# A change to a kernel

A Trainium2 kernel in raw Bass. Each change is traced through the code before it is run; then its result is given, and at the end why.

## The inputs

The reference program's inputs, by name, type and shape:

~~~text
x: float32 [3125, 256]
src: int32 [50000]
dst: int32 [50000]
edge_type_8: int32 [50000]
edge_weight: float32 [50000]
L0_gnn_weight: float32 [256, 256]
L0_gnn_bias: float32 [256]
L1_gnn_weight: float32 [8, 256, 256]
L1_gnn_bias: float32 [256]
~~~

## The kernel

This version passes the check below. Parts that the changes do not touch are left out, as marked.

~~~python
import concourse.bass as bass
from concourse import mybir
from contextlib import ExitStack
def gnn_kernel(nc, x, src, dst, etype, ew, w0, b0, w1, b1, out):
    f32, i32 = mybir.dt.float32, mybir.dt.int32
    bf16, f16, f32r = mybir.dt.bfloat16, mybir.dt.float16, mybir.dt.float32r
    ALU = mybir.AluOpType
    ACT = mybir.ActivationFunctionType
    ds = bass.ds
    P = 128
    N, D = x.shape
    E = src.shape[0]
    R = w1.shape[0]
    KC = D // P
    NB = -(-N // P)
    NFULL = N // P
    NREST = N - NFULL * P
    NP = NB * P
    EP = 125
    EC = E // EP
    CH = 2
    CCS = (200, 200, 110, 135, 155)
    NS = len(CCS)
    CC = max(CCS)
    G = 5
    OFF = [sum(CCS[0 if s < CH else CH:s]) for s in range(NS)]
    TGS = [-(-EP * c // P) for c in CCS]
    TS = [tg + NB - 1 for tg in TGS]
    T, TG = max(TS), max(TGS)
    MS = [sum(TS[:s]) for s in range(NS + 1)]
    GS = [sum(TGS[:s]) for s in range(NS + 1)]
    FR = 4
    SR = FR * G
    LAG = 4
    AH = 5
    OR = 10
    RF = 4
    RING = 4
    RR = 32
    ENDING = 20
    assert EP * EC == E and sum(CCS[:CH]) == EC == sum(CCS[CH:])
    assert all(c % G == 0 and EP * c % P and tg % RF == 0 and t % LAG == 0 and P < t <= 2 * P and RR < tg < 256
               for c, tg, t in zip(CCS, TGS, TS))
    BEHIND = (0, 8, 3, 3, 3)
    def at_step(m, c):
        return c * (TS[m] - ENDING) // CCS[m + 1]
    def columns_at(m, t):
        return [c for c in range(CCS[m + 1]) if at_step(m, c) == t]
    def every(m):
        return 4 if TS[m] > 190 else 2
    def chain(m):
        return every(m) * NB
    def place_step(m, j):
        first, last = chain(m) + 24, TS[m] - ENDING + 2
        return first + j * (last - first) // (PAIRS - 1)
    TU = 5
    SG = 8
    HR = 2
    TAIL = 28
    G1 = R // 2
    CP = 130
    CQ = CCS[0] - CP
    FIRST = [b * 9 // 2 for b in range(NB)]
    MORE = 45
    assert CP % G == 0 and MORE % G == 0 and FIRST[-1] < CP and NB == TU * TU
    def last_apart(s):
        return s == NS - 1
    def begins(s, k):
        return EP * CCS[s] * k // (NB - 1 if last_apart(s) else NB)
    def ends(s, k):
        return TS[s] if k == NB - 1 else begins(s, k + 1) // P + k + 1
    ENDED = [ends(NS - 1, k) for k in range(NB)]
    READY = [ends(CH - 1, k) for k in range(NB)]
    NEED = [[t - min(k for k in range(NB) if t < ends(s, k)) for t in range(TS[s])] for s in range(NS)]
    assert all(0 <= b - a <= 1 for n in NEED for a, b in zip(n, n[1:])) and all(n[-1] == tg - 1 for n, tg in zip(NEED, TGS))
    RANK_UNIT = 32768
    Q = 32
    PARTS = ((0, RANK_UNIT), (Q, P), (2 * Q, 1))
    KP = 3 * Q
    OTHER = 2.0 ** 20
    PAIRS = (NB + 1) // 2
    XP = ((0, 6), (6, 12), (12, 18), (18, NFULL))
    HELD = 20
    NSF = (5, 5, 2, 2, 2)
    EPS = 1e-5
    KEY_LOW = 16
    table0 = nc.dram_tensor("table0", [NP, D], f32, kind="Internal").ap()
    table1 = nc.dram_tensor("table1", [R * NP, D], f32, kind="Internal").ap()
    tables = (table0, table1)
    scattered = nc.dram_tensor("scattered", [P * T, 2], f32, kind="Internal").ap()
    back_rows = scattered.rearrange("(p t) k -> p (t k)", p=P)
    def col0(s):
        return CP + sum(CCS[1:s]) if s else 0
    ctx = ExitStack()
    with ctx:
        def sb(name, shape, dt=f32):
            return ctx.enter_context(nc.sbuf_tensor(name, shape, dt))
        at = {}
        def sb_under(name, shape, dt=f32):
            at[name] = -(-nc.sbuf_base // 32) * 32
            return sb(name, shape, dt)
        def sb_over(under, name, shape, dt, off=0):
            return nc.alloc_sbuf_tensor_at(name, shape, dt, offset=at[under] + off)
        def sem(name):
            return ctx.enter_context(nc.semaphore(name))
# ... lines 106 to 114 left out
        part = sb("part", [P, 1])
        ident = sb("ident", [P, P])
        ones = sb("ones", [P, P])
        zeros16 = sb("zeros16", [P, 2 * T], bf16)
# ... lines 119 to 135 left out
        ew_part = [sb_under(f"ew_part{k}", [EP, EC]) for k in range(3)]
# ... lines 137 to 177 left out
        at_tile = [sb(f"at_tile{k}", [P, 2, TG]) for k in range(2)]
        idx_T = sb("idx_T", [P, 2, P])
# ... lines 180 to 182 left out
        idx = [sb(f"idx{k}", [P, T], i32) for k in range(2)]
# ... lines 184 to 186 left out
        before = sb_over("rows", "before", [P, P], f32, off=HELD * D * 4)
# ... lines 188 to 215 left out
        bank = [ctx.enter_context(nc.psum_tensor(f"bank{i}", [P, 512], f32)) for i in range(8)]
        SB = (0, 1, 6)
        RANK = bank[7]
        def bank_h0(k):
            return bank[(5, 3)[k % 2]][:, 0:D].rearrange("p (k n) -> p k n", k=KC)
        def bank_t0(k):
            return bank[(4, 2)[k % 2]][:, 0:D]
        def ring_of(s):
            return (oh_p0, oh_f0) if s < CH else (oh_p, oh_f)
        def sorted_field(s, k):
            return bank[SB[k // 2]][:, k % 2 * TS[s]:(k % 2 + 1) * TS[s]]
        transposed = bank[1][:, 0:D].rearrange("p (k n) -> p k n", k=KC)
        def steps_of(s, h):
            return min(P, TS[s] - h * P)
        def index_steps(s, h):
            return bank[SB[0]][0:steps_of(s, h), h * P:(h + 1) * P]
        def index_tiles(s):
            return bank[SB[0]][:, 2 * P:2 * P + TGS[s]]
        def ring_rows(s):
            return rows1 if s >= CH else rows0
        def table_bank(q):
            return bank[5 + q % 2]
        def totals(s):
            return RANK[0:KP, 0:CCS[s]]
        def place_bank(s, j):
            return (bank[2] if s == 0 and j % 2 else RANK)[0:EP, :]
        def column(k):
            return RANK[0:KP, 320 + k:321 + k]
        def message_bank(m, t):
            pair = t // 2 + (MS[m] - MS[CH] if m >= CH else 0) // 2
            return bank[2 + pair % (3 if m == 1 else 4)][:, t % 2 * D:(t % 2 + 1) * D]
        def message_ring(m, t):
            if m in (1, CH) and t < RING:
                return RING
            return 6 if m == 1 else 2 * RING
# ... lines 251 to 287 left out
        s_sorted = sem("s_sorted")
        s_index = sem("s_index")
        s_decoded = sem("s_decoded")
        s_stats = [sem(f"s_stats{i}") for i in range(2)]
# ... lines 292 to 298 left out
        s_wlo = sem("s_wlo")
        s_mm = [sem(f"s_mm{i}") for i in range(2)]
        s_staged = sem("s_staged")
        s_stored0 = [sem(f"s_stored0_{k}") for k in range(2)]
        s_stored1 = [sem(f"s_stored1_{u}") for u in range(SG)]
        s_bankfree = sem("s_bankfree")
        s_agg = sem("s_agg")
        s_recip = sem("s_recip")
        s_idxstep = sem("s_idxstep")
        s_idxturned = sem("s_idxturned")
        s_idxT = sem("s_idxT")
        s_idxtile = sem("s_idxtile")
        s_rows = [sem(f"s_rows{u}") for u in range(RR)]
        s_ohm = sem("s_ohm")
        s_msg = sem("s_msg")
        s_acc = sem("s_acc")
        s_final = sem("s_final")
        s_out = sem("s_out")
        block = ctx.enter_context(nc.Block())
        @block.sync
        def _(sp):
            def edges(a):
                return a.rearrange("(p c) -> p c", p=EP)
            sp.dma_start(dst_i[:, :], edges(dst)).then_inc(s_dst, 16)
            sp.dma_start(src_i[:, :], edges(src)).then_inc(s_edges, 16)
# ... lines 324 to 327 left out
            x_blocks = x[0:NFULL * P, :].rearrange("(b p) d -> p b d", p=P)
            for k, (lo, hi) in enumerate(XP):
                sp.dma_start(x_sb[:, lo:hi, :], x_blocks[:, lo:hi, :]).then_inc(s_xpart[k], 16)
            sp.dma_start(w0_sb[:, :, :], w0.rearrange("(k p) d -> p k d", p=P)).then_inc(s_w, 16)
            sp.dma_start(bias1[:, :], b1.partition_broadcast(P)).then_inc(s_bias, 16)
# ... lines 333 to 369 left out
        def _(pool):
            allow = dict(allow_small_or_imprecise_dtypes=True)
            nc.gpsimd.iota(iota_p[:, :], pattern=[[1, P]], base=0, channel_multiplier=0, **allow)
            nc.gpsimd.iota(part[:, :], pattern=[[0, 1]], base=0, channel_multiplier=1, **allow)
# ... lines 374 to 379 left out
            nc.gpsimd.iota(iota_g16[:, :, :], pattern=[[1, P], [0, G]], base=0, channel_multiplier=0,
                           **allow).then_inc(s_const, 1)
            pool.wait_ge(s_zeroed, 32)
            pool.wait_ge(s_pay, 1)
            pool.nop(nofuse=True)
            for c in range(CQ):
                pool.indirect_dma_start(
                    out=scattered[:, :], out_offset=bass.IndirectOffsetOnAxis(ap=place[:, c:c + 1], axis=0),
                    in_=pay[:, c, :], in_offset=None).then_inc(s_scat, 16)
            pool.wait_ge(s_scat, 16 * CQ)
            pool.wait_ge(s_h[0], 2)
            pool.dma_start(back[:, :, :].rearrange("p t k -> p (t k)"), back_rows).then_inc(s_back, 16)
            for k in range(2):
                pool.wait_ge(s_stored0[k], (NB + 1 - k) // 2 * 16)
            def gathers(s, table):
                pool.wait_ge(s_index, s + 1)
                for t in range(TGS[s]):
                    g = GS[s] + t
                    if t % RF == 0:
                        before_t, m = t + RF - 1 - RR, s
                        if before_t < 0 and s not in (0, CH):
                            before_t, m = before_t + TGS[s - 1], s - 1
                        if before_t >= 0:
                            pool.wait_ge(s_msg, MS[m] + min(TS[m] - 1, before_t + NB - 1) + 1)
                        pool.nop(nofuse=True)
                    pool.indirect_dma_start(
                        out=ring_rows(s)[:, g % RR, :], out_offset=None, in_=table[:, :],
                        in_offset=bass.IndirectOffsetOnAxis(ap=idx[s % 2][:, t:t + 1], axis=0),
                    ).then_inc(s_rows[g % RR], 16)
            for s in range(CH):
                gathers(s, table0)
            for q in range(NB * G1 - SG, NB * G1):
                pool.wait_ge(s_stored1[q % SG], 16 * (q // SG + 1))
            for s in range(CH, NS):
                gathers(s, table1)
        @block.scalar
        def _(act):
# ... lines 417 to 420 left out
            def mean(b):
                nc.scalar.activation(x1_sb[:, b, :], x_sb[:, b, :], ACT.Identity, scale=-1.0 / D,
                                     accum_out=st_mean[:, b:b + 1]).then_inc(s_stats[0], 1)
            def deviation(b):
                nc.scalar.activation(x1_sb[:, b, :], x_sb[:, b, :], ACT.Square, bias=st_mean[:, b:b + 1],
                                     accum_out=st_sq[:, b:b + 1]).then_inc(s_stats[0], 1)
# ... lines 427 to 429 left out
            deviation(NFULL)
            for k, (lo, hi) in enumerate(XP):
                act.wait_ge(s_xpart[k], 16)
                for b in range(lo, hi):
                    mean(b)
                act.wait_ge(s_stats[0], 2 + lo + hi)
                for b in range(lo, hi):
                    deviation(b)
            act.wait_ge(s_stats[0], 2 * NB)
            nc.scalar.activation(st_std[:, :], st_sq[:, :], ACT.Sqrt, bias=eps_t[:, 0:1],
                                 scale=1.0 / D).then_inc(s_std[0], 1)
            def scaled_fields(s, group, r, cols):
                act.wait_ge(s_ohp, group + (col0(s) // G + 1))
                if s == 0:
                    fields = ((4, ew_part[2]),) if cols >= MORE else ((3, ew_part[1]), (4, ew_part[2]))
                elif s < CH:
                    fields = ((2, ew_part[0]), (3, ew_part[1]), (4, ew_part[2]))
                else:
                    fields = ((0, hi32[s % 2]), (1, lo32[s % 2]))
                places, into = ring_of(s)
                for v in range(G):
                    for k, f in fields:
                        last = nc.scalar.activation(into[k][:, r, :, v], places[:, r, :, v], ACT.Copy,
                                                    scale=f[:, cols + v:cols + v + 1])
                    last.then_inc(s_fieldready, 1)
            act.wait_ge(s_norm[0], 1)
            act.wait_ge(s_ewpart, 1)
            def table0_part(c):
                for b in range(NB):
                    k = b % TU
                    if c == FIRST[b]:
                        if b >= TU:
                            act.wait_ge(s_tp[0], b - TU + 1)
                        nc.scalar.activation(h0[:, k, :], x_sb[:, b, :], ACT.Relu, bias=shift[:, b:b + 1],
                                             scale=rstd[:, b:b + 1]).then_inc(s_h[0], 1)
                    if c == FIRST[b] + 11:
                        act.wait_ge(s_tp[0], b + 1)
                        if b >= TU:
                            act.wait_ge(s_mm[0], b - TU + 1)
                        nc.scalar.activation(hT0[:, k, :, :], bank_h0(b), ACT.Copy).then_inc(s_hT[0], 1)
                    if c == FIRST[b] + 24:
                        act.wait_ge(s_mm[0], b + 1)
                        if b > 1:
                            act.wait_ge(s_stored0[b % 2], b // 2 * 16)
                        nc.scalar.activation(stage0[:, b % 2, :], bank_t0(b), ACT.Copy).then_inc(s_staged, 1)
            for c in range(FIRST[-1] + 25):
                if c < CP and c % G == 0:
                    scaled_fields(0, c // G, c // G % FR, c)
                table0_part(c)
            def sort_group(s, c):
                scaled_fields(s, c // G, c // G % FR, c + (OFF[s] if s < CH else 0))
            def phase(m):
                for c in range(0, CCS[m + 1], G):
                    sort_group(m + 1, c)
            phase(0)
            act.wait_ge(s_w, 16 * (1 + KC))
            for k in range(KC):
                nc.scalar.activation(w1_hi[:, k, :, :], w1_sb[:, k, :, :], ACT.Copy).then_inc(s_whi, 1)
            x1_flat = x1_sb[:, :, :].rearrange("p b d -> p (b d)")
            def table_part(t):
                for k in range(NB):
                    if t == READY[k] + 6:
                        act.wait_ge(s_stats[1], k + 1)
                        nc.scalar.activation(st_std[:, k:k + 1], mv[:, k, 1:2], ACT.Sqrt,
                                             bias=eps_t[:, 0:1]).then_inc(s_std[1], 1)
                    if t == READY[k] + 10:
                        _, (off,) = nc.values_load_multi_w_load_instructions(
                            ready_off[0:1, k:k + 1], engines=[mybir.EngineType.Activation], min_val=0,
                            max_val=(NB - 1) * D,
                            skip_runtime_bounds_check_because="ready_off holds block numbers times D")
                        act.wait_ge(s_norm[1], k + 1)
                        if k >= HR:
                            act.wait_ge(s_tp[1], k + 1 - HR)
                        nc.scalar.activation(h_ring[:, k % HR, :], x1_flat[:, ds(off, D)], ACT.Relu,
                                             bias=shift[:, k:k + 1], scale=rstd[:, k:k + 1]).then_inc(s_h[1], 1)
                    if t == READY[k] + 15:
                        act.wait_ge(s_tp[1], k + 1)
                        if k >= HR:
                            act.wait_ge(s_mm[1], (k + 1 - HR) * G1)
                        nc.scalar.activation(hT_hi[:, k % HR, :, :], transposed, ACT.Copy).then_inc(s_hT[1], 1)
                    for g in range(G1):
                        if t == READY[k] + 21 + 2 * g:
                            q = k * G1 + g
                            act.wait_ge(s_mm[1], q + 1)
                            if q >= SG:
                                act.wait_ge(s_stored1[q % SG], 16 * (q // SG))
                            nc.scalar.activation(stage1[:, q % SG, :], table_bank(q)[:, :],
                                                 ACT.Copy).then_inc(s_bankfree, 1)
# ... lines 518 to 530 left out
        def _(dve):
            steps = [0]
            def step(ins):
                steps[0] += 1
                ins.then_inc(s_dve, 1)
                dve.wait_ge(s_dve, steps[0])
            V = nc.vector
            dve.sem_inc(s_acc, 1)
# ... lines 539 to 552 left out
            def chunk(a, s):
                return a[:, OFF[s]:OFF[s] + CCS[s]]
            def own(a, s):
                return a[:, 0:CCS[s]]
            def buckets(s):
                node = dst_i if s < CH else src_i
                step(V.tensor_scalar(own(tmp_i, s), chunk(node, s), 7, None, ALU.logical_shift_right))
                step(V.tensor_copy(own(bucket, s), own(tmp_i, s)))
            def keys(s):
                node, other = (dst_i, src_i) if s < CH else (src_i, dst_i)
                hi, lo = (hi16, lo16) if s < CH else (hi32, lo32)
                as_i = own(tmp_i, s)
                as_f, key_lo, key_hi, row_f = (own(a, s) for a in scratch)
                step(V.tensor_scalar(as_i, chunk(node, s), P - 1, None, ALU.bitwise_and))
                step(V.tensor_copy(key_lo, as_i))
                step(V.tensor_copy(row_f, chunk(other, s)))
                if s >= CH:
                    step(V.tensor_copy(as_f, chunk(type_i, s)))
                    step(V.scalar_tensor_tensor(row_f, as_f, float(NP), row_f, ALU.mult, ALU.add))
                step(V.tensor_copy(as_i, row_f))
                step(V.tensor_scalar(as_i, as_i, 4, None, ALU.logical_shift_right))
                step(V.tensor_copy(key_hi, as_i))
                step(V.scalar_tensor_tensor(as_f, key_hi, -float(KEY_LOW), row_f, ALU.mult, ALU.add))
                step(V.tensor_scalar(own(hi[s % 2], s), key_hi, 1.0, None, ALU.add))
                step(V.scalar_tensor_tensor(own(lo[s % 2], s), as_f, float(P), key_lo, ALU.mult, ALU.add))
            def first_half(s):
                return pos_acc[:, 0:CCS[s]]
            def both_halves(s):
                return pos_acc[:, 0:2 * CCS[s]]
            def masks(s, b):
                V.tensor_scalar(mask[:, b * CCS[s]:(b + 1) * CCS[s]], own(bucket, s), iota_p[0:EP, b:b + 1], None,
                                ALU.is_equal).then_inc(s_mask, 1)
            def count_ahead(s, piece=None):
                if piece in (None, 0):
                    dve.wait_ge(s_total, s + 1)
                    step(V.tensor_copy(own(in_column, s), totals(s)))
                if piece in (None, 1):
                    step(V.tensor_tensor_scan(own(ahead, s), own(in_column, s), own(in_column, s), 0.0, ALU.add, ALU.max))
            def counts(s):
                return ahead[0:NB, CCS[s] - 1:CCS[s]]
# ... lines 593 to 606 left out
            def take_places(s, j):
                dve.wait_ge(s_places, j + (s * PAIRS + 1))
                dve.wait_ge(s_min, j + s * PAIRS)
                acc = first_half(s) if j == PAIRS - 1 else both_halves(s)
                V.tensor_tensor(acc, acc, place_bank(s, j)[:, 0:CCS[s] if j == PAIRS - 1 else 2 * CCS[s]],
                                ALU.min).then_inc(s_min, 1)
            def block_edges(s, piece=None):
                count_ahead(s, piece)
                if piece in (None, 2):
                    V.tensor_scalar(diag[:, :], ident_q[:, :], counts(s), None, ALU.mult).then_inc(s_diag, 1)
            def rank_chain(s, u):
                if 1 <= u <= 3:
                    block_edges(s, u - 1)
                if u == 5:
                    order_keys(s, 0)
                if u == 8:
                    order_keys(s, 1)
                if 12 <= u <= 17:
                    begin_blocks(s, u - 12)
                if u in (21, 22):
                    step_tiles(s, u - 21)
# ... lines 628 to 663 left out
            def step_tiles(s, piece=None):
                k, n_steps = s % 3, TS[s]
                if piece in (None, 0):
                    dve.wait_ge(s_tilerow, s + 1)
                    V.tensor_scalar(tile_off[k][:, 0:n_steps], RANK[0:1, 0:n_steps], -float(D), float((NB - 1) * D), ALU.mult, ALU.min)
                    V.tensor_tensor(step_tile[:, 0:n_steps], iota_t16[0:1, 0:n_steps], RANK[0:1, T:T + n_steps], ALU.add)
                    for h in range(2):
                        n = steps_of(s, h)
                        last = V.tensor_scalar(tile_col[0:n, h:h + 1], RANK[0:n, 2 * T + h:2 * T + h + 1], part[0:n, 0:1],
                                               float(h * P), ALU.add, ALU.add)
                    if s in (CH - 1, NS - 1):
                        row, off = (done_row, done_off) if s == NS - 1 else (ready_row, ready_off)
                        V.tensor_scalar(row[:, :], RANK[0:1, 448:448 + NB], float(P), None, ALU.mult)
                        V.tensor_scalar(off[:, :], RANK[0:1, 448:448 + NB], float(D), None, ALU.mult)
                    step(last)
                if piece in (None, 1):
                    step(V.tensor_scalar(slot_off[k][:, 0:n_steps], step_tile[:, 0:n_steps], float(GS[s]), None, ALU.add))
                    for h in range(2):
                        n = steps_of(s, h)
                        V.tensor_scalar(at_tile[s % 2][0:n, h, 0:TGS[s]], iota_t16[0:n, 0:TGS[s]], tile_col[0:n, h:h + 1], None,
                                        ALU.is_equal)
                    step(V.tensor_scalar(slot_off[k][:, 0:n_steps], slot_off[k][:, 0:n_steps], RR - 1, D.bit_length() - 1,
                                         ALU.bitwise_and, ALU.logical_shift_left))
                    V.sem_inc(s_tileoff, 1)
# ... lines 688 to 704 left out
            def over_places(a, c):
                return a[:, c:c + G].rearrange("p (m g) -> p m g", m=1).broadcast_to(group_of)
            def sort_fields(s, c, group, r):
                places, into = ring_of(s)
                dve.wait_ge(s_sortfree, c + (G + col0(s)))
                V.tensor_tensor(places[:, r, :, :], iota_g16[0:EP, :, :], over_places(pos_p[s % 2], c),
                                ALU.is_equal).then_inc(s_ohp, 1)
                if s < CH:
                    dve.wait_ge(s_ohp, group + col0(s) // G + 1)
                    V.tensor_tensor(into[0][:, r, :, :], places[:, r, :, :], over_places(hi16[s % 2], c), ALU.mult)
                    V.tensor_tensor(into[1][:, r, :, :], places[:, r, :, :], over_places(lo16[s % 2], c), ALU.mult)
                if s == 0:
                    V.tensor_tensor(into[2][:, r, :, :], places[:, r, :, :], over_places(ew16[0], c), ALU.mult)
                    if c >= MORE:
                        V.tensor_tensor(into[3][:, r, :, :], places[:, r, :, :], over_places(ew16[1], c), ALU.mult)
            def sort_tile(s, c):
                V.tensor_scalar(oh_t[:, c % SR, 0:TS[s]], iota_t16[0:EP, 0:TS[s]], pos_t[s % 2][:, c:c + 1], None,
                                ALU.is_equal).then_inc(s_sortready, 1)
            def steps_wide(a, s):
                return a[:, 0:TS[s]]
            def decode_index(s):
                q = s % 2
                dec_i, dec_j = (steps_wide(dec[k], s).bitcast(i32) for k in (0, 1))
                dec_f, dec_g = steps_wide(dec[2], s), steps_wide(dec[3], s)
                dve.wait_ge(s_sorted, s + 1)
                step(V.tensor_copy(dec_g, sorted_field(s, 0)))
                step(V.scalar_tensor_tensor(dec_f, dec_g, float(KEY_LOW * P), sorted_field(s, 1), ALU.mult, ALU.add))
                if s == 0:
                    dve.wait_ge(s_back, 16)
                    step(V.tensor_tensor(dec_f, dec_f, back[:, :, 0], ALU.add))
                step(V.tensor_copy(dec_i, dec_f))
                step(V.tensor_scalar(dec_j, dec_i, 7, None, ALU.logical_shift_right))
                V.tensor_scalar(steps_wide(idx[q], s).bitcast(f32), dec_j, -float(KEY_LOW), 0.0, ALU.add,
                                ALU.max).then_inc(s_idxstep, 1)
            def turn_index(s):
                dve.wait_ge(s_idxturned, s + 1)
                for h in range(2):
                    last = V.tensor_copy(idx_T[0:steps_of(s, h), h, :], index_steps(s, h))
                last.then_inc(s_idxT, 1)
            def tile_index(s):
                dve.wait_ge(s_idxtile, s + 1)
                V.tensor_copy(idx[s % 2][:, 0:TGS[s]], index_tiles(s)).then_inc(s_index, 1)
            def decode_local(s):
                q = s % 2
                dec_i, dec_k = (steps_wide(dec[k], s).bitcast(i32) for k in (0, 3))
                dec_f, dec_g = steps_wide(dec[2], s), steps_wide(dec[3], s)
                at, weight = steps_wide(local[q], s), steps_wide(ew_s[q], s)
                step(V.tensor_scalar(dec_k, dec_i, P - 1, None, ALU.bitwise_and))
                step(V.tensor_copy(at, dec_k))
                step(V.tensor_scalar(dec_g, dec_f, 0.0, -2.0 * P, ALU.is_equal, ALU.mult))
                step(V.tensor_tensor(at, at, dec_g, ALU.add))
                if s < CH:
                    step(V.tensor_copy(dec_g, sorted_field(s, 2)))
                    step(V.tensor_tensor(dec_g, dec_g, sorted_field(s, 3), ALU.add))
                    step(V.tensor_tensor(weight, dec_g, sorted_field(s, 4), ALU.add))
                if s == 0:
                    step(V.tensor_tensor(weight, weight, back[:, :, 1], ALU.add))
                V.sem_inc(s_decoded, 1)
            def one_hot(s, t):
                slot = (MS[s] + t) % OR
                if s < CH:
                    V.tensor_scalar(oh_m[:, slot, :], iota_p[:, :], local[s % 2][:, t:t + 1],
                                    ew_s[s % 2][:, t:t + 1], ALU.is_equal, ALU.mult).then_inc(s_ohm, 1)
                else:
                    V.tensor_scalar(oh_m[:, slot, :], iota_p[:, :], local[s % 2][:, t:t + 1], None,
                                    ALU.is_equal).then_inc(s_ohm, 1)
            def offsets(s, t):
                _, got = nc.values_load_multi_w_load_instructions(
                    tile_off[s % 3][0:1, t:t + LAG], engines=[mybir.EngineType.DVE], min_val=0,
                    max_val=(NB - 1) * D, skip_runtime_bounds_check_because="step_tiles() clamps them")
                return got
            def accumulate(s, off, t):
                acc = (x1_sb if s < CH else agg1)[:, :, :].rearrange("p b d -> p (b d)")
                dve.wait_ge(s_acc, MS[s] + t + 1)
                V.tensor_tensor(acc[:, ds(off, D)], acc[:, ds(off, D)], message_bank(s, t), ALU.add).then_inc(s_acc, 1)
            def steps_of_phase(m, side=None, summed=None, after=None):
                for t in range(TS[m]):
                    back = (m, t - LAG) if t >= LAG else (m - 1, TS[m - 1] - LAG + t) if m not in (0, CH) else None
                    if back and t % LAG == 0:
                        got = offsets(*back)
                    if back and t % 2 == 0:
                        dve.wait_ge(s_msg, MS[back[0]] + back[1] + 2)
                    if m + 1 < NS:
# ... lines 788 to 803 left out
            def last_sums(m, summed=None):
                got = offsets(m, TS[m] - LAG)
                for u in range(LAG):
                    t = TS[m] - LAG + u
                    if u % 2 == 0:
                        dve.wait_ge(s_msg, MS[m] + t + 2)
                    accumulate(m, got[u], t)
                    if summed:
                        summed(t + 1)
            def rank_side(m, t):
                s, gap = m + 2, every(m)
                if t % gap == 1 and t // gap < NB:
                    masks(s, t // gap)
                if chain(m) <= t < chain(m) + 23:
                    rank_chain(s, t - chain(m))
                for j in range(PAIRS):
                    if t == place_step(m, j) + (3 if gap == 4 else 2):
                        take_places(s, j)
            def next_side(m, t):
                u = t - (TS[m] - ENDING)
                s = m + 1
                if u == BEHIND[s] + (3 if s < CH else 2):
                    decode_index(s)
                if u == (13 if s < CH else 9):
                    turn_index(s)
                if u == (14 if s < CH else 11):
                    decode_local(s)
                if u == (16 if s < CH else 13):
                    tile_index(s)
            def both_sides(m):
                def side(t):
                    if m + 2 < NS:
                        rank_side(m, t)
                    if m + 1 < NS:
                        next_side(m, t)
                return side
            def phase(m):
                if m + 2 < NS:
                    buckets(m + 2)
                steps_of_phase(m, side=both_sides(m))
                if m + 2 < NS:
                    keys(m + 2)
                    positions(m + 2)
# ... lines 847 to 859 left out
            positions(0)
            scattered_cols = slice(CP, CCS[0])
            V.tensor_copy(pay[:, :, 1], ew_f[:, scattered_cols])
            V.scalar_tensor_tensor(pay[:, :, 0], hi16[0][:, scattered_cols], float(KEY_LOW * P),
# ... lines 864 to 866 left out
            step(V.tensor_copy(ew16[0][:, :], ew_f[:, :]))
            V.tensor_copy(ew_part[0][:, :], ew16[0][:, :])
            step(V.tensor_tensor(ew_f[:, :], ew_f[:, :], ew16[0][:, :], ALU.subtract))
            step(V.tensor_copy(ew16[1][:, :], ew_f[:, :]))
            V.tensor_copy(ew_part[1][:, :], ew16[1][:, :])
            V.tensor_tensor(ew_part[2][:, :], ew_f[:, :], ew16[1][:, :], ALU.subtract).then_inc(s_ewpart, 1)
            dve.wait_ge(s_std[0], 1)
            step(V.reciprocal(rstd[:, :], st_std[:, :]))
            step(V.tensor_tensor(shift[:, :], st_mean[:, :], rstd[:, :], ALU.mult))
            V.sem_inc(s_norm[0], 1)
            def rank_part(c):
                if c == 1:
                    step_tiles(0)
                if c == 2:
                    buckets(1)
                if 3 <= c < 3 + NB:
                    masks(1, c - 3)
                if c == 32:
                    block_edges(1)
                if c == 42:
                    order_keys(1)
                if c == 52:
                    begin_blocks(1)
                if c == 62:
                    step_tiles(1)
                if c >= 74 and (c - 74) % 4 == 0 and (c - 74) // 4 < PAIRS:
                    take_places(1, (c - 74) // 4)
            dve.wait_ge(s_const, 3)
            for c in range(CP):
                if c % G == 0:
                    sort_fields(0, c, c // G, c // G % FR)
                sort_tile(0, c)
                rank_part(c)
            decode_index(0)
            turn_index(0)
            tile_index(0)
            decode_local(0)
            for u in range(AH):
                one_hot(0, u)
            keys(1)
            positions(1)
            dve.wait_ge(s_x1, 32)
            phase(0)
            x1_flat = x1_sb[:, :, :].rearrange("p b d -> p (b d)")
            def table_part(t):
                if t in (4, 8):
                    k = t // 4 - 1
                    dve.wait_ge(s_whi, k + 1)
                    V.tensor_tensor(w1_lo[:, k, :, :], w1_sb[:, k, :, :], w1_hi[:, k, :, :].bitcast(f32),
                                    ALU.subtract).then_inc(s_wlo, 1)
                for k in range(NB):
                    if t == READY[k] + LAG:
                        _, (off,) = nc.values_load_multi_w_load_instructions(
                            ready_off[0:1, k:k + 1], engines=[mybir.EngineType.DVE], min_val=0,
                            max_val=(NB - 1) * D,
                            skip_runtime_bounds_check_because="ready_off holds block numbers times D")
                        dve.wait_ge(s_acc, MS[1] + READY[k] + 1)
                        V.tensor_tensor(x1_flat[:, ds(off, D)], x1_flat[:, ds(off, D)], bias0[:, :],
                                        ALU.add).then_inc(s_biased, 1)
                        dve.wait_ge(s_biased, k + 1)
                        V.bn_stats(bn6[:, k, :], x1_flat[:, ds(off, D)]).then_inc(s_agg, 1)
                    if t == READY[k] + LAG + 1:
                        dve.wait_ge(s_agg, k + 1)
                        V.bn_aggr(mv[:, k, :], bn6[:, k, :]).then_inc(s_stats[1], 1)
                    if t == READY[k] + LAG + 6:
                        dve.wait_ge(s_std[1], k + 1)
                        V.reciprocal(rstd[:, k:k + 1], st_std[:, k:k + 1]).then_inc(s_recip, 1)
                    if t == READY[k] + LAG + 7:
                        dve.wait_ge(s_recip, k + 1)
                        V.scalar_tensor_tensor(shift[:, k:k + 1], mv[:, k, 0:1], -1.0, rstd[:, k:k + 1],
                                               ALU.mult, ALU.mult).then_inc(s_norm[1], 1)
                    if t == READY[k] + 19:
                        dve.wait_ge(s_hT[1], k + 1)
                        if k >= HR:
                            dve.wait_ge(s_mm[1], (k + 1 - HR) * G1)
                        V.tensor_tensor(hT_lo[:, k % HR, :, :], transposed, hT_hi[:, k % HR, :, :].bitcast(f32),
                                        ALU.subtract).then_inc(s_hlo, 1)
# ... lines 944 to 977 left out
        def _(pe):
            TE = nc.tensor
            pe.sem_inc(s_sortfree, SR)
            def count_block(s, b):
                if b == 0 and s:
                    pe.wait_ge(s_min, s * PAIRS)
                    pe.wait_ge(s_tileoff, s)
                pe.wait_ge(s_mask, s * NB + b + 1)
                last = TE.matmul(totals(s), tape[:, NB - 1 - b:NB - 1 - b + KP], mask[:, b * CCS[s]:(b + 1) * CCS[s]],
                                 start=(b == 0), stop=(b == NB - 1))
                if b == NB - 1:
                    last.then_inc(s_total, 1)
            def key_rows(s):
                pe.wait_ge(s_diag, s + 1)
                TE.matmul(RANK[0:NB, 208:208 + KP], ones[0:NB, 0:NB], diag[:, :], start=True,
                          stop=True).then_inc(s_keyrow, 1)
            def begin_blocks(s):
                pe.wait_ge(s_fewer, s + 1)
                kw = dict(start=True, stop=True)
                TE.matmul(column(0), lie_before[:, :], ones[0:NB, 0:1], **kw)
                TE.matmul(column(1), fewer[:, :], ones[0:NB, 0:1], **kw).then_inc(s_ordered, 1)
            def spread_places(s, j):
                bs = range(2 * j, min(2 * j + 2, NB))
                if j == 0:
                    pe.wait_ge(s_first, s + 1)
                    if s:
                        pe.wait_ge(s_tileoff, s + 1)
                    else:
                        pe.wait_ge(s_selw, 1)
                ahead_of = 2 if s == 0 else 1
                if j >= ahead_of:
                    pe.wait_ge(s_min, s * PAIRS + j + 1 - ahead_of)
                into, n_cols = place_bank(s, j), CCS[s]
                TE.matmul(into[:, 0:len(bs) * n_cols], rank_w[:, :], mask[:, bs[0] * n_cols:(bs[-1] + 1) * n_cols],
                          start=True, stop=False)
                for n, b in enumerate(bs):
                    last = TE.matmul(into[:, n * n_cols:(n + 1) * n_cols], sel_w[:, b, :], first16[:, 0:n_cols],
                                     start=False, stop=(n == len(bs) - 1))
                last.then_inc(s_places, 1)
            def step_tiles(s):
                pe.wait_ge(s_ended, s + 1)
                kw = dict(start=True, stop=True)
                TE.matmul(RANK[0:1, 0:TS[s]], part[0:NB, 0:1], ended[:, 0:TS[s]], **kw)
                TE.matmul(RANK[0:1, T:T + TS[s]], col_rank[0:NB, 0:1], ended[:, 0:TS[s]], **kw)
                for h in range(2):
                    n = steps_of(s, h)
                    TE.matmul(RANK[0:n, 2 * T + h:2 * T + h + 1], ended[:, h * P:h * P + n], col_rank[0:NB, 0:1], **kw)
                TE.matmul(RANK[0:1, 448:448 + NB], part[0:NB, 0:1], at_rank[:, :], **kw).then_inc(s_tilerow, 1)
            def turn_index(s):
                pe.wait_ge(s_idxstep, s + 1)
                steps = idx[s % 2][:, :].bitcast(f32)
                for h in range(2):
                    last = TE.transpose(index_steps(s, h), steps[:, h * P:h * P + steps_of(s, h)], ident[:, :])
                last.then_inc(s_idxturned, 1)
            def tile_index(s):
                pe.wait_ge(s_idxT, s + 1)
                for h in range(2):
                    n = steps_of(s, h)
                    last = TE.matmul(index_tiles(s), idx_T[0:n, h, :], at_tile[s % 2][0:n, h, 0:TGS[s]],
                                     start=(h == 0), stop=(h == 1))
                last.then_inc(s_idxtile, 1)
            def sort_edges(s, kind):
                for k in range(0, NSF[s], 2):
                    w = TS[s] * min(2, NSF[s] - k)
                    last = TE.matmul(bank[SB[k // 2]][:, 0:w], zeros16[0:EP, 0:P], zeros16[0:EP, 0:w],
                                     start=(kind == "open"), stop=(kind == "close"))
                if kind == "close":
                    last.then_inc(s_sorted, 1)
            def sort_column(s, c):
                pe.wait_ge(s_fieldready, c + (col0(s) + 1))
                pe.wait_ge(s_sortready, c + (col0(s) + 1))
                _, fields = ring_of(s)
                for k in range(NSF[s]):
                    last = TE.matmul(sorted_field(s, k), fields[k][:, c // G % FR, :, c % G], oh_t[:, c % SR, 0:TS[s]],
                                     start=False, stop=False)
                last.then_inc(s_sortfree, 1)
            rows_flat = [ring_rows(s)[:, :, :].rearrange("p r d -> p (r d)") for s in range(NS)]
            def slots(s, t):
                _, got = nc.values_load_multi_w_load_instructions(
                    slot_off[s % 3][0:1, t:t + LAG], engines=[mybir.EngineType.PE], min_val=0,
                    max_val=(RR - 1) * D, skip_runtime_bounds_check_because="step_tiles() masks them")
                return got
            def step_message(m, t, slot):
                pe.wait_ge(s_ohm, MS[m] + t + 1)
                if t == 0 or NEED[m][t] > NEED[m][t - 1]:
                    g = GS[m] + NEED[m][t]
                    pe.wait_ge(s_rows[g % RR], 16 * (g // RR + 1))
                if t % 2 == 0 and MS[m] + t >= message_ring(m, t):
                    pe.wait_ge(s_acc, MS[m] + t + 3 - message_ring(m, t))
                TE.matmul(message_bank(m, t), oh_m[:, (MS[m] + t) % OR, :], rows_flat[m][:, ds(slot, D)],
                          start=True, stop=True).then_inc(s_msg, 1)
            def phase(m, side=None):
                pe.wait_ge(s_decoded, m + 1)
                sort = m + 1 < NS
                if sort:
                    pe.wait_ge(s_index, m + 1)
                    sort_edges(m + 1, "open")
                for t in range(TS[m]):
                    if t % LAG == 0:
                        got = slots(m, t)
                    step_message(m, t, got[t % LAG])
                    if sort:
                        lag = BEHIND[m + 1]
                        for c in columns_at(m, t - lag):
                            sort_column(m + 1, c)
                        if t == TS[m] - ENDING + lag - 1:
                            sort_edges(m + 1, "close")
                        u = t - (TS[m] - ENDING)
                        if u == (11 if m + 1 < CH else 6):
                            turn_index(m + 1)
                        if u == (15 if m + 1 < CH else 10):
                            tile_index(m + 1)
                    if side:
                        side(t)
                    if m + 2 < NS:
                        ranks(m, t)
# ... lines 1094 to 1117 left out
            step_tiles(0)
            def table0_part(c):
                for b in range(NB):
                    if c == FIRST[b] + 4:
                        pe.wait_ge(s_h[0], b + 1)
                        if b > 1:
                            pe.wait_ge(s_hT[0], b - 1)
                        for j in range(KC):
                            last = TE.transpose(bank_h0(b)[:, j, :], h0[:, b % TU, j * P:(j + 1) * P], ident[:, :])
                        last.then_inc(s_tp[0], 1)
                    if c == FIRST[b] + 15:
                        pe.wait_ge(s_hT[0], b + 1)
                        if b > 1:
                            pe.wait_ge(s_staged, b - 1)
                        for j in range(KC):
                            last = TE.matmul(bank_t0(b), hT0[:, b % TU, j, :], w0_sb[:, j, :],
                                             start=(j == 0), stop=(j == KC - 1))
                        last.then_inc(s_mm[0], 1)
            for c in range(CP):
                sort_column(0, c)
                table0_part(c)
                if 4 <= c < 4 + NB:
                    count_block(1, c - 4)
                if c == 33:
                    key_rows(1)
                if c == 44:
                    begin_blocks(1)
                if c == 54:
                    step_tiles(1)
                if c >= 66 and (c - 66) % 4 == 0 and (c - 66) // 4 < PAIRS:
                    spread_places(1, (c - 66) // 4)
            for c in range(CP, FIRST[-1] + 16):
                table0_part(c)
            sort_edges(0, "close")
            turn_index(0)
            tile_index(0)
            phase(0)
            def table_part(t):
                for k in range(NB):
                    if t == READY[k] + 13:
                        pe.wait_ge(s_h[1], k + 1)
                        if k:
                            pe.wait_ge(s_hlo, k)
                        for j in range(KC):
                            last = TE.transpose(transposed[:, j, :], h_ring[:, k % HR, j * P:(j + 1) * P], ident[:, :])
                        last.then_inc(s_tp[1], 1)
                    half = t - READY[k] - 18
                    if 0 <= half < G1 * KC:
                        g, j = divmod(half, KC)
                        q = k * G1 + g
                        if half == 0:
                            pe.wait_ge(s_hlo, k + 1)
                        if j == 0 and q >= 2:
                            pe.wait_ge(s_bankfree, q - 1)
                        for v, (h, w) in enumerate(((hT_hi, w1_hi), (hT_hi, w1_lo), (hT_lo, w1_hi))):
                            last = TE.matmul(table_bank(q)[:, :], h[:, k % HR, j, :],
                                             w[:, j, 2 * g:2 * g + 2, :].rearrange("p r d -> p (r d)"),
                                             start=(j + v == 0), stop=(j == KC - 1 and v == 2))
                        if j == KC - 1:
                            last.then_inc(s_mm[1], 1)
# ... lines 1178 to 1184 left out
_INS = ['x', 'src', 'dst', 'edge_type_8', 'edge_weight', 'L0_gnn_weight', 'L0_gnn_bias', 'L1_gnn_weight', 'L1_gnn_bias']
_OUTS = [((3125, 256), 'float32')]
def kernel(**inputs):
# ... lines 1188 to 1193 left out
    for name in _INS:
        a = _np.ascontiguousarray(inputs[name])
        arrays[f"in_{name}_dram"] = a
        args.append(nc.dram_tensor(f"in_{name}_dram", a.shape, _mybir.dt.from_np(a.dtype), kind="ExternalInput").ap())
    for i, (shape, dtype) in enumerate(_OUTS):
        dt = _mybir.dt.from_np(_np.dtype(dtype))
        args.append(nc.dram_tensor(f"out_{i}_dram", shape, dt, kind="ExternalOutput").ap())
# ... lines 1201 to 1204 left out
~~~

## The check

Each version is built for the chip and then run in the instruction-level simulator with its race detector on. The run must end, and the outputs must be finite and agree with the reference within bounds. A version can fail by a data race, a semaphore race, a deadlock, NaN or inf, wrong values, a read of memory that it has not written, or a refusal by the build. The simulator fills memory that was never written with NaN and refuses most reads of bytes that still belong to an earlier tile.

## Change 1, to the kernel above

~~~diff
--- before.py
+++ after.py
@@ -60,9 +60,11 @@
     G1 = R // 2
     CP = 130
     CQ = CCS[0] - CP
-    FIRST = [b * 9 // 2 for b in range(NB)]
-    MORE = 45
-    assert CP % G == 0 and MORE % G == 0 and FIRST[-1] < CP and NB == TU * TU
+    FIRST = [4 + 4 * b for b in range(NB)]
+    FAST = 32
+    def middle_on_vector(c):
+        return c // G % 2 == 1
+    assert CP % G == 0 and FIRST[-1] + 25 <= CP and NB == TU * TU and FAST % RF == 0 and FAST + NB <= P
     def last_apart(s):
         return s == NS - 1
     def begins(s, k):
@@ -308,6 +310,10 @@
         s_idxturned = sem("s_idxturned")
         s_idxT = sem("s_idxT")
         s_idxtile = sem("s_idxtile")
+        s_fastturned = sem("s_fastturned")
+        s_fastT = sem("s_fastT")
+        s_fasttile = sem("s_fasttile")
+        s_fast = sem("s_fast")
         s_rows = [sem(f"s_rows{u}") for u in range(RR)]
         s_ohm = sem("s_ohm")
         s_msg = sem("s_msg")
@@ -392,9 +398,14 @@
             for k in range(2):
                 pool.wait_ge(s_stored0[k], (NB + 1 - k) // 2 * 16)
             def gathers(s, table):
-                pool.wait_ge(s_index, s + 1)
+                if s == 0:
+                    pool.wait_ge(s_fast, 1)
+                else:
+                    pool.wait_ge(s_index, s + 1)
                 for t in range(TGS[s]):
                     g = GS[s] + t
+                    if s == 0 and t == FAST:
+                        pool.wait_ge(s_index, 1)
                     if t % RF == 0:
                         before_t, m = t + RF - 1 - RR, s
                         if before_t < 0 and s not in (0, CH):
@@ -441,7 +452,7 @@
             def scaled_fields(s, group, r, cols):
                 act.wait_ge(s_ohp, group + (col0(s) // G + 1))
                 if s == 0:
-                    fields = ((4, ew_part[2]),) if cols >= MORE else ((3, ew_part[1]), (4, ew_part[2]))
+                    fields = ((4, ew_part[2]),) if middle_on_vector(cols) else ((3, ew_part[1]), (4, ew_part[2]))
                 elif s < CH:
                     fields = ((2, ew_part[0]), (3, ew_part[1]), (4, ew_part[2]))
                 else:
@@ -472,8 +483,8 @@
                         if b > 1:
                             act.wait_ge(s_stored0[b % 2], b // 2 * 16)
                         nc.scalar.activation(stage0[:, b % 2, :], bank_t0(b), ACT.Copy).then_inc(s_staged, 1)
-            for c in range(FIRST[-1] + 25):
-                if c < CP and c % G == 0:
+            for c in range(CP):
+                if c % G == 0:
                     scaled_fields(0, c // G, c // G % FR, c)
                 table0_part(c)
             def sort_group(s, c):
@@ -715,7 +726,7 @@
                     V.tensor_tensor(into[1][:, r, :, :], places[:, r, :, :], over_places(lo16[s % 2], c), ALU.mult)
                 if s == 0:
                     V.tensor_tensor(into[2][:, r, :, :], places[:, r, :, :], over_places(ew16[0], c), ALU.mult)
-                    if c >= MORE:
+                    if middle_on_vector(c):
                         V.tensor_tensor(into[3][:, r, :, :], places[:, r, :, :], over_places(ew16[1], c), ALU.mult)
             def sort_tile(s, c):
                 V.tensor_scalar(oh_t[:, c % SR, 0:TS[s]], iota_t16[0:EP, 0:TS[s]], pos_t[s % 2][:, c:c + 1], None,
@@ -741,9 +752,17 @@
                 for h in range(2):
                     last = V.tensor_copy(idx_T[0:steps_of(s, h), h, :], index_steps(s, h))
                 last.then_inc(s_idxT, 1)
+            def fast_index():
+                dve.wait_ge(s_fastturned, 1)
+                V.tensor_copy(idx_T[:, 0, :], index_steps(0, 0)).then_inc(s_fastT, 1)
+                dve.wait_ge(s_idxturned, 1)
+                V.tensor_copy(idx_T[0:steps_of(0, 1), 1, :], index_steps(0, 1)).then_inc(s_idxT, 1)
+                dve.wait_ge(s_fasttile, 1)
+                V.tensor_copy(idx[0][:, 0:FAST], index_tiles(0)[:, 0:FAST]).then_inc(s_fast, 1)
             def tile_index(s):
+                lo = 0 if s else FAST
                 dve.wait_ge(s_idxtile, s + 1)
-                V.tensor_copy(idx[s % 2][:, 0:TGS[s]], index_tiles(s)).then_inc(s_index, 1)
+                V.tensor_copy(idx[s % 2][:, lo:TGS[s]], index_tiles(s)[:, lo:]).then_inc(s_index, 1)
             def decode_local(s):
                 q = s % 2
                 dec_i, dec_k = (steps_wide(dec[k], s).bitcast(i32) for k in (0, 3))
@@ -898,9 +917,9 @@
                 sort_tile(0, c)
                 rank_part(c)
             decode_index(0)
-            turn_index(0)
+            fast_index()
+            decode_local(0)
             tile_index(0)
-            decode_local(0)
             for u in range(AH):
                 one_hot(0, u)
             keys(1)
@@ -1029,11 +1048,20 @@
                 for h in range(2):
                     last = TE.transpose(index_steps(s, h), steps[:, h * P:h * P + steps_of(s, h)], ident[:, :])
                 last.then_inc(s_idxturned, 1)
+            def fast_index():
+                pe.wait_ge(s_idxstep, 1)
+                steps = idx[0][:, :].bitcast(f32)
+                TE.transpose(index_steps(0, 0), steps[:, 0:P], ident[:, :]).then_inc(s_fastturned, 1)
+                TE.transpose(index_steps(0, 1), steps[:, P:P + steps_of(0, 1)], ident[:, :]).then_inc(s_idxturned, 1)
+                pe.wait_ge(s_fastT, 1)
+                TE.matmul(index_tiles(0)[:, 0:FAST], idx_T[:, 0, :], at_tile[0][:, 0, 0:FAST], start=True,
+                          stop=True).then_inc(s_fasttile, 1)
             def tile_index(s):
                 pe.wait_ge(s_idxT, s + 1)
+                lo = 0 if s else FAST
                 for h in range(2):
                     n = steps_of(s, h)
-                    last = TE.matmul(index_tiles(s), idx_T[0:n, h, :], at_tile[s % 2][0:n, h, 0:TGS[s]],
+                    last = TE.matmul(index_tiles(s)[:, lo:], idx_T[0:n, h, :], at_tile[s % 2][0:n, h, lo:TGS[s]],
                                      start=(h == 0), stop=(h == 1))
                 last.then_inc(s_idxtile, 1)
             def sort_edges(s, kind):
@@ -1146,10 +1174,8 @@
                     step_tiles(1)
                 if c >= 66 and (c - 66) % 4 == 0 and (c - 66) // 4 < PAIRS:
                     spread_places(1, (c - 66) // 4)
-            for c in range(CP, FIRST[-1] + 16):
-                table0_part(c)
             sort_edges(0, "close")
-            turn_index(0)
+            fast_index()
             tile_index(0)
             phase(0)
             def table_part(t):
~~~

### Trace

1. Hunks in order.
- Constants: `FIRST` becomes 4+4b. `MORE` is replaced by `FAST = 32` and `middle_on_vector`, and the assert changes.
- Four new semaphores: `s_fastturned`, `s_fastT`, `s_fasttile`, `s_fast`.
- Pool `gathers`: s=0 starts on `s_fast`, and `s_index` is waited for at t=32.
- ScalarE: field 3 of sort 0 goes by group parity, and the loop ends at CP.
- VectorE `sort_fields`: the same parity for `into[3]`.
- VectorE: new `fast_index`, touching `idx_T`, `idx[0]` and bank 0. `tile_index` starts at column 32 for s=0.
- VectorE main: order is fast_index, decode_local, tile_index.
- TensorE: new `fast_index`, and `tile_index` starts at 32 for s=0.
- TensorE main: the tail loop of `table0_part` goes, and fast_index replaces turn_index.

2. Sizes. D=256 and NB=25. CCS[0]=200 gives 25000 edges, TGS[0]=196, TS[0]=220. `FIRST[24]` = 100, and 100+25 = 125 <= 130, so the assert holds. FAST % 4 = 0 and 32+25 = 57 <= 128 hold too. The last ScalarE event is at c=124 and the last TensorE event at c=115. Both loops run to 129, so the removed tail drops nothing.

3. Can the denser FIRST deadlock? TensorE at FIRST[b]+4 waits `s_hT[0] >= b-1`, made on ScalarE at FIRST[b-2]+11 = FIRST[b]+3. TensorE at FIRST[b]+15 waits `s_staged >= b-1`, made at FIRST[b-2]+24 = FIRST[b]+16, one step ahead of it. For b=2 (FIRST=12), TensorE step 27 needs ScalarE step 28. There ScalarE waits `s_mm[0] >= 1`, TensorE step 19, and the hT event at c=27 (b=3) waits `s_tp[0] >= 4`, TensorE step 20. The field groups it passes need `s_ohp` up to c=25, and VectorE needs `s_sortfree` for columns about 15 back. For b=24, TensorE step 115 needs ScalarE step 116, which needs mm of b=22 at step 107 and the group at c=115. VectorE's group at 115 needs columns up to 99. At c=74+4j VectorE waits for spread at 66+4j, eight back; TensorE's own `s_min` wait looks four ahead. No cycle appears. The DMA store depends only on staging, its body being left out.

4. Are the rings for h0, hT0, banks 5/3, banks 4/2 and stage0 safe at the new spacing? Each reuse has a counted wait (`b - TU + 1`, `b - 1`, `b // 2 * 16`) that does not depend on FIRST. Closed by those waits.

5. Parity of field 3. The group's slot is c//5 % 4, so odd groups use slots 1 and 3. For c=0 ScalarE writes fields 3 and 4. For c=5 VectorE writes `into[3]` and ScalarE field 4. For c=125, group 25 is odd, so VectorE again. The two tests use the same function and the same c, so each slot is filled exactly once. ScalarE's write follows `s_ohp`, which follows VectorE's `s_sortfree` wait; TensorE waits for both `s_fieldready` and `s_sortready`. Values are unchanged, since both multiply the 0/1 place by the same middle part of the weight.

6. Is `idx[0]` overwritten while TensorE still reads it? Both transposes read it (columns 0:128 and 128:220). VectorE writes 0:32 only after `dve.wait_ge(s_idxturned, 1)`, set by the second transpose, and after `s_fasttile`. Matmuls complete in program order, so both reads are over. Later VectorE writes 32:196 while Pool's gathers read columns 0..31: disjoint bytes. Pool at t=32 waits `s_index >= 1`. Closed.

7. Are the fast tile values complete? Tile t lies at a step no later than t+24, so tiles 0..31 need steps up to 55, all within half 0. One matmul with `idx_T[:, 0, :]` and `at_tile[0][:, 0, 0:32]` suffices. Bank 0 columns 256:288 are written with start=True. The slow tile_index writes 288:452, its start clearing bits but not data. Its h=1 matmul adds onto columns h=0 has just marked. The slice `index_tiles(0)[:, 32:]` is 164 wide, and so is the moving operand. Values agree.

8. Bank 0 by time. TensorE issues
`TE.transpose(index_steps(0, 0), ...).then_inc(s_fastturned, 1)` and, with no wait between,
`TE.transpose(index_steps(0, 1), ...).then_inc(s_idxturned, 1)`.
VectorE does `dve.wait_ge(s_fastturned, 1)` and copies `index_steps(0, 0)`, that is bank[0][0:128, 0:128]. The second transpose writes bank[0][0:92, 128:256]. Is the second transpose ordered against that copy? The copy waits only for the first. TensorE does not wait for `s_fastT` until after issuing the second. Nothing orders them. The columns are disjoint, but the bank is the same and quadrants 0 to 2 are shared. The Trainium skill (PSUM) says that a TensorE write and a VectorE read in one bank and quadrant at once collide whether or not the bytes coincide, and that the guard must be by bank. The old turn_index signalled only after both halves, so this overlap is new.

9. Next pair. After `s_fastT`, TensorE writes bank 0 columns 256:288. VectorE, after `s_idxturned`, copies bank[0][0:92, 128:256]. The matmul waits only for `s_fastT`, the earlier copy. VectorE's second copy follows that same copy and does not wait for `s_fasttile`. Again unordered, same bank and quadrants, and both start right after the first copy finishes.

10. Third pair. TensorE's tile_index(0) waits `s_idxT >= 1` and writes columns 288:452 of bank 0. VectorE, after `s_fasttile`, reads `index_tiles(0)[:, 0:FAST]` of bank 0. No wait on `s_fast` stands before the TensorE matmuls. Unordered too.

11. The moved decode_local(0). It reads sorted fields 2 and 3 in bank 1 and field 4 in bank 6, while TensorE works in bank 0. It writes `dec`, `local` and `ew_s`, not `idx`. This move is clean. TensorE's phase(0) opens sort 1 only after `s_decoded` and `s_index`, so banks 0, 1 and 6 are then free.

12. Does the surrounding code guard by bank? Messages share a bank in pairs. VectorE waits for both messages of the pair, and TensorE waits `s_acc` at even t before refilling. Everything printed keeps engines off a bank in use; the new fast path alone does not.

13. Message banks 2..5 after the shortened table phase: TensorE's first message waits `s_rows`, whose gather waited for all `s_stored0`, hence for all ScalarE staging reads. Closed.

14. Weighing. Schedule, values, index bytes and field parity hold. The fault is in bank 0: three TensorE-write against VectorE-read pairs that no semaphore orders, the first being the second transpose against the copy of half 0. The forecast is a PSUM bank conflict reported as a data race; the remaining doubt is whether disjoint columns are reported.

Verdict before the run: it fails with a data race (chance of passing: 17 in 100).

### Result

The version failed with a data race.

~~~text
PsumBankConflict: PSUM bank conflict (core 0): DVE READ(bank0) and the earlier PE WRITE(bank0) both use PSUM bank 0, partitions 0-31, and nothing orders them: the earlier instruction is PE instruction #900 and engine DVE is only synchronized with PE instructions through #899.
Prior Instruction I-19926 :  PE Matmult out=[dt.float32@bank0_set+128:[[512, 92], [1, 128]]] in=[dt.float32@ident_set:[[128, 128], [1, 128]], dt.float32@idx0_set+128:[[220, 128], [1, 92]]] start_tensor_calc=True stop_tensor_calc=True is_transpose=True tile_size=(128, 128) tile_position=(0, 0)  update:S[s_idxturned]++1
Current Instruction I-7346 : DVE TensorCopy wait:S[s_fastturned]>=1 out=[dt.float32@idx_T_set:[[256, 128], [1, 128]]] in=[dt.float32@bank0_set:[[512, 128], [1, 128]]]  update:S[s_fastT]++1
~~~

## Trying a fix

Step 8 found this fault: PE #900, I-19926, is the second transpose; DVE I-7346 copies half 0 on `s_fastturned`, which reaches only #899. Steps 9 and 10 name the same slip twice more. Bank 0 needs strictly alternating writes and reads, so all three pairs are mended.

~~~diff
--- before.py
+++ after.py
@@ -756,8 +756,8 @@
                 dve.wait_ge(s_fastturned, 1)
                 V.tensor_copy(idx_T[:, 0, :], index_steps(0, 0)).then_inc(s_fastT, 1)
+                dve.wait_ge(s_fasttile, 1)
+                V.tensor_copy(idx[0][:, 0:FAST], index_tiles(0)[:, 0:FAST]).then_inc(s_fast, 1)
                 dve.wait_ge(s_idxturned, 1)
                 V.tensor_copy(idx_T[0:steps_of(0, 1), 1, :], index_steps(0, 1)).then_inc(s_idxT, 1)
-                dve.wait_ge(s_fasttile, 1)
-                V.tensor_copy(idx[0][:, 0:FAST], index_tiles(0)[:, 0:FAST]).then_inc(s_fast, 1)
             def tile_index(s):
                 lo = 0 if s else FAST
@@ -1053,8 +1053,9 @@
                 steps = idx[0][:, :].bitcast(f32)
                 TE.transpose(index_steps(0, 0), steps[:, 0:P], ident[:, :]).then_inc(s_fastturned, 1)
-                TE.transpose(index_steps(0, 1), steps[:, P:P + steps_of(0, 1)], ident[:, :]).then_inc(s_idxturned, 1)
                 pe.wait_ge(s_fastT, 1)
                 TE.matmul(index_tiles(0)[:, 0:FAST], idx_T[:, 0, :], at_tile[0][:, 0, 0:FAST], start=True,
                           stop=True).then_inc(s_fasttile, 1)
+                pe.wait_ge(s_fast, 1)
+                TE.transpose(index_steps(0, 1), steps[:, P:P + steps_of(0, 1)], ident[:, :]).then_inc(s_idxturned, 1)
             def tile_index(s):
                 pe.wait_ge(s_idxT, s + 1)
~~~

Bank 0 now alternates: transpose, copy, fast matmul, copy on `s_fast`, second transpose, copy on `s_idxT`, slow matmuls. Each side waits for the other, and both engines use the same order, so no cycle arises. The fast copy writes `idx[0]` columns 0 to 31 while the pending transpose reads 128 to 219, which is disjoint. What remains is a hidden fault in the denser `FIRST` or the earlier gathers; their printed waits hold, so passing is likely. Chance of passing: 86 in 100.

The patched version passed the check.

The run confirms that the order cures the fault in the simulator; the patched version was not run on a chip. Each of the three pairs has to be ordered, since its two accesses share a bank and quadrants. Strict alternation is one way to do that and not a need of bank 0: the old `turn_index` issued two transposes and then two copies, with one wait between them. The patch takes away three possible overlaps: the second transpose beside the copy of half 0, the fast matmul beside the copy of half 1, and the slow matmuls beside the copy of the fast tiles. The early `s_fast` start stays.

## Why change 1 failed

The Trainium skill (PSUM) gives the deciding rule: two engines must be ordered per bank and quadrant, not per address. Before the change `turn_index` signalled only on its last transpose, and VectorE waited for that before either copy. On a chip, accesses that overlapped in time would raise `PSUM_COLLISION` and mostly give the reader wrong data, as the skill measures.

The trace in hindsight. Step 8 decided it, naming exactly the reported pair. The result settles the doubt left in step 14: the checker does report disjoint columns of one bank. Steps 9 and 10 named two further pairs, which the message does not name. By the code the patched version has neither: `s_fast` precedes the second transpose, and `s_idxT` now follows the fast-tile copy. Step 3 leans on left-out bodies such as the stores, and step 12's sweep over the printed code was broad.

To carry over. When one completion signal for several TensorE writes into a PSUM bank is split so that a reader can start earlier, check that every TensorE write which the earlier signal does not cover is ordered against the reader, by a wait on either side, wherever the two share the bank and a quadrant, even where the columns are disjoint.
